# A change to a kernel

A Trainium2 kernel in Tile. Each change is traced through the code before it is run; then its result is given, and at the end why.

## The inputs

The reference program's inputs, by name, type and shape:

~~~text
L0_attn_x: float32 [16, 256, 128]
L0_attn_Wq: float32 [128, 128]
L0_attn_bq: float32 [128]
L0_attn_Wk: float32 [128, 32]
L0_attn_bk: float32 [32]
L0_attn_Wv: float32 [128, 32]
L0_attn_bv: float32 [32]
L0_attn_Wo: float32 [128, 128]
L0_attn_bo: float32 [128]
L0_attn_g1: float32 [128]
L0_attn_b1: float32 [128]
L0_attn_Wf1: float32 [128, 512]
L0_attn_bf1: float32 [512]
L0_attn_Wf2: float32 [512, 128]
L0_attn_bf2: float32 [128]
L0_attn_g2: float32 [128]
L0_attn_b2: float32 [128]
L0_ffn_gate_w: float32 [8, 128]
L0_ffn_w1: float32 [8, 448, 128]
L0_ffn_w2: float32 [8, 128, 448]
L0_ffn_w3: float32 [8, 448, 128]
~~~

## The kernel

This version passes the check below.

~~~python
from contextlib import ExitStack, contextmanager
import numpy as np
import concourse.bass as bass
import concourse.tile as tile
from concourse import mybir
from concourse._compat import with_exitstack
from concourse.bass import ts
from concourse.masks import make_identity
F32 = mybir.dt.float32
BF16 = mybir.dt.bfloat16
F16 = mybir.dt.float16
I32 = mybir.dt.int32
AF = mybir.ActivationFunctionType
ALU = mybir.AluOpType
AX = mybir.AxisListType
B, T, D = 16, 256, 128
H, KVH, HD = 16, 4, 8
GRP = H // KVH
WIN = 32
DFF = 512
E, F = 8, 448
EPS = 1e-5
JITTER2 = 0.02
NEG = -(2.0**100)
BELOW_ALL = -3e38
P = 128
R = 2
NB = B // R
BT = R * T // P
NU = 2
UT = NB // NU * BT
SB = T // WIN
GD = KVH * HD
KEYS = 2 * WIN
NFC = 4
FT = F - 3 * P
NDF = DFF // P
NTOK = B * T
TT = NTOK // P
TOP = 2
NSLOT = TOP * TT + E - 1
SG = 4
ROW = D + 2
WEXP = 2 * F + NFC * D
WQ, WK, WKS, WV = 0, 256, 320, 384
NW = 416
COLS = ["g1", "b1", "g2", "b2"]
def _packs(*groups):
    out = []
    for g in groups:
        parts, c0 = {}, 0
        for name, *shape in g:
            parts[name] = (c0, shape)
            c0 += int(np.prod(shape))
        out.append({"parts": parts, "width": c0})
    return out
PACKS = _packs(
    [
        ("gate", 32), ("cols", len(COLS)), ("first", E), ("lower", P), ("tile_start", NSLOT),
        ("keep", E * UT), ("spare", NSLOT), ("lanes", P), ("numbers", TT),
    ],
    [("wall", NW), ("tabq", T), ("cosk", T), ("sink", T), ("qbias", 7), ("kmask", 2 * KVH)],
    [("oh", P), ("mk", 6 * P)],
    [("wo", GRP, D), ("bo", D), ("bf2", D), ("wf1", DFF), ("bf1", NDF), ("wf2", NDF, D)],
)
@with_exitstack
def attn_moe_kernel(ctx: ExitStack, tc: tile.TileContext, a: dict, out: bass.AP):
    nc = tc.nc
    const = ctx.enter_context(tc.tile_pool(name="const", bufs=1))
    sb = ctx.enter_context(tc.tile_pool(name="sb", bufs=2))
    sm = ctx.enter_context(tc.tile_pool(name="sm", bufs=3))
    dram = ctx.enter_context(tc.tile_pool(name="dram", bufs=1, space=bass.MemoryType.DRAM))
    pa = ctx.enter_context(tc.tile_pool(name="pa", bufs=5, space=bass.MemoryType.PSUM))
    ph = ctx.enter_context(tc.tile_pool(name="ph", bufs=2, space=bass.MemoryType.PSUM))
    py = ctx.enter_context(tc.tile_pool(name="py", bufs=1, space=bass.MemoryType.PSUM))
    def bc(ap, axis, n):
        shape = list(ap.shape)
        shape.insert(axis, n)
        return ap.unsqueeze(axis).to_broadcast(shape)
    def bank(name):
        return pa.tile([P, 512], F32, tag="pa", name=name)
    def half(r):
        return slice(64 * r, 64 * r + 64)
    def quarter(r):
        return slice(32 * r, 32 * r + 32)
    x_blk = a["x"].rearrange("b t d -> (b t) d").rearrange("(n c p) d -> n p c d", c=BT, p=P)
    out_blk = out[0:NTOK].rearrange("(n c p) d -> n p c d", c=BT, p=P)
    packs = {}
    def pack(k, where):
        t = where.tile(
            [P, PACKS[k]["width"]], F32, tag="pr" if where is sb else f"pack{k}", name=f"pack{k}",
            bufs=3 if where is sb else 1,
        )
        nc.sync.dma_start(t, a[f"pack{k}"])
        for name, (c0, shape) in PACKS[k]["parts"].items():
            v = t[:, c0 : c0 + int(np.prod(shape))]
            if len(shape) == 2:
                v = v.rearrange("p (a b) -> p a b", b=shape[1])
            packs[name] = v
    xs = [sb.tile([P, BT, D], F32, tag="x", name=f"x_{n}", bufs=NB) for n in range(NB)]
    for n in range(NB):
        nc.sync.dma_start(xs[n], x_blk[n])
        if n == 1:
            pack(0, const)
    pack(1, const)
    pack(2, sb)
    pack(3, const)
    gate, cols, first, lower = (packs[k] for k in ("gate", "cols", "first", "lower"))
    tile_start, keep, spare = (packs[k] for k in ("tile_start", "keep", "spare"))
    numbers = packs["numbers"]
    wall, tabq, cosk, sink = (packs[k] for k in ("wall", "tabq", "cosk", "sink"))
    qbias, kmask = packs["qbias"], packs["kmask"]
    wo, bo, bf2 = packs["wo"], packs["bo"], packs["bf2"]
    wf1, bf1, wf2 = packs["wf1"], packs["bf1"], packs["wf2"]
    ident = const.tile([P, P], F32, tag="ident", name="ident")
    make_identity(nc, ident)
    ones = const.tile([P, P], F32, tag="ones", name="ones")
    nc.vector.memset(ones, 1.0)
    eps = const.tile([P, 2], F32, tag="eps", name="eps")
    nc.vector.memset(eps[:, 0:1], EPS)
    nc.vector.memset(eps[:, 1:2], EPS * EPS)
    power = const.tile([P, BT], F32, tag="power", name="power")
    nc.vector.memset(power, -0.5)
    def col(name):
        k = COLS.index(name)
        return cols[:, k : k + 1]
    table = dram.tile([NTOK, ROW], F32, tag="table", name="table")
    adds = [
        nc.sync.dma_start(
            out.rearrange("(c p) d -> p c d", p=P), bc(bf2, 1, TT + 1)
        )
    ]
    def add(i):
        tc.add_manual_dep(
            i.ins, adds[-1].ins.name,
            mybir.DependencyInfo(mybir.DependencyClass.Sync, mybir.DependencyReason.DATA),
            reason="they may share rows",
        )
        adds.append(i)
    def stats(src, n, name):
        st = sm.tile([P, n, 6], F32, tag=f"ln_st{n}", name=f"st_{name}")
        mv = sm.tile([P, n, 2], F32, tag=f"ln_mv{n}", name=f"mv_{name}")
        for t in range(n):
            nc.vector.bn_stats(st[:, t, :], src(t))
        for t in range(n):
            nc.vector.bn_aggr(mv[:, t, :], st[:, t, :])
        return mv
    def small(n, tag, name):
        return sm.tile([P, n], F32, tag=f"ln_{tag}{n}", name=f"{tag}_{name}")
    def behind(*found):
        stack = ExitStack()
        for i in found:
            stack.enter_context(tc.issue_after(i))
        return stack
    @contextmanager
    def in_order():
        traced = nc.cur_bb.bb.instructions
        ahead = traced[-1]
        yield
        start = next(k for k in reversed(range(len(traced))) if traced[k] is ahead) + 1
        for i in traced[start:]:
            e = i.engine
            if e not in (mybir.EngineType.PE, mybir.EngineType.DVE, mybir.EngineType.Activation):
                continue
            if e in ends:
                tc.add_manual_dep(
                    i, ends[e].name,
                    mybir.DependencyInfo(
                        mybir.DependencyClass.NoSync, mybir.DependencyReason.DATA
                    ),
                    reason="in_order",
                )
            ends[e] = i
    ends = {}
    def normed(dst, src, scale, shift, name):
        rows = sb.tile([P, BT, D], F32, tag="rows", name=f"rows_{name}", bufs=4)
        for t in range(BT):
            nc.scalar.activation(
                rows[:, t, :], src(t), AF.Identity,
                bias=shift[:, t : t + 1], scale=scale[:, t : t + 1],
            )
        yield
        pt = bank(f"pt_{name}")
        for t in range(BT):
            nc.tensor.transpose(pt[:, ts(t, P)], rows[:, t, :], ident)
        nc.scalar.copy(dst, pt)
    sg = const.tile([P, TT], F32, tag="sg", name="sg")
    counts = const.tile([P, NU, E], F32, tag="counts", name="counts")
    hots = const.tile([P, TOP, TT, E], F32, tag="hots", name="hots")
    places = const.tile([P, TT, E], F32, tag="places", name="places")
    number_of = const.tile([P, TT], F16, tag="number_of", name="number_of")
    found_at = {}
    nT = [None] * NB
    xns, norm, routed = {}, {}, {}
    def tokens(n):
        return lambda t: xs[n][:, t, :]
    def moments(u):
        n = UT
        st = sm.tile([P, n, 6], F32, tag="st_all", name=f"st_{u}", bufs=2)
        for t in range(n):
            nc.vector.bn_stats(st[:, t, :], xs[(u * UT + t) // BT][:, t % BT, :])
            if t == BT - 1:
                yield
        m2 = sm.tile([P, n], F32, tag="m2", name=f"m2_{u}", bufs=2)
        dv = sm.tile([P, 2, n], F32, tag="dv", name=f"dv_{u}", bufs=2)
        d, v = dv[:, 0], dv[:, 1]
        nc.vector.tensor_tensor(d, st[:, :, 1], st[:, :, 4], ALU.subtract)
        nc.vector.tensor_tensor(v, st[:, :, 2], st[:, :, 5], ALU.add)
        nc.vector.tensor_tensor(d, d, d, ALU.mult)
        nc.vector.scalar_tensor_tensor(v, d, D / 4.0, v, ALU.mult, ALU.add)
        roots = sm.tile([P, 2, n], F32, tag="roots", name=f"roots_{u}", bufs=2)
        nc.scalar.activation(roots[:, 0], v, AF.Sqrt, bias=eps[:, 0:1], scale=1.0 / D)
        nc.scalar.activation(roots[:, 1], v, AF.Sqrt, bias=eps[:, 1:2], scale=(1.0 + EPS) / D)
        nc.vector.tensor_tensor(m2, st[:, :, 1], st[:, :, 4], ALU.add)
        yield
        r = const.tile([P, 2, n], F32, tag=f"r{u}", name=f"r_{u}")
        nc.vector.reciprocal(r, roots)
        sh = const.tile([P, 2, n], F32, tag=f"sh{u}", name=f"sh_{u}")
        nc.vector.scalar_tensor_tensor(sh, bc(m2, 1, 2), -0.5, r, ALU.mult, ALU.mult)
        norm[u] = r, sh
        yield
        nc.vector.tensor_tensor(sg[:, ts(u, n)], roots[:, 1], r[:, 0], ALU.mult)
    def norm_on(eng, dst, src, scale, shift):
        if eng is nc.scalar:
            nc.scalar.activation(dst, src, AF.Identity, bias=shift, scale=scale)
        else:
            eng.tensor_scalar(dst, src, scale, shift, ALU.mult, ALU.add)
    def rows_in(u, some, eng):
        r, sh = norm[u]
        if u not in xns:
            xns[u] = sb.tile([P, UT, ROW], F32, tag="xn", name=f"xn_{u}", bufs=NU)
        for t in some:
            norm_on(
                eng, xns[u][:, t, 0:D], xs[(u * UT + t) // BT][:, t % BT, :],
                r[:, 0, t : t + 1], sh[:, 0, t : t + 1],
            )
    def turn(n, engines):
        u, k = divmod(n, NB // NU)
        r, sh = norm[u]
        rows = sb.tile([P, BT, D], F32, tag="rows", name=f"rows_n{n}", bufs=4)
        for t in range(BT):
            c = BT * k + t
            norm_on(
                engines[t], rows[:, t, :], xs[n][:, t, :], r[:, 1, c : c + 1], sh[:, 1, c : c + 1]
            )
        yield
        pt = bank(f"pt_n{n}")
        for t in range(BT):
            nc.tensor.transpose(pt[:, ts(t, P)], rows[:, t, :], ident)
        nT[n] = sb.tile([P, BT * P], F32, tag="nT", name=f"nT_{n}", bufs=NB)
        nc.scalar.copy(nT[n], pt)
        yield
        if k == 0:
            routed[u] = bank(f"pgt_{u}")
        nc.tensor.matmul(routed[u][quarter(k), :], lhsT=gate, rhs=nT[n], start=True, stop=True)
    def by_token(u):
        g = sb.tile([P, BT * P], F32, tag="gT", name=f"g_{u}", bufs=5)
        nc.scalar.copy(g, routed[u])
        pg = ph.tile([P, BT, NB // NU, 32], F32, tag="ph", name=f"pg_{u}")
        for t in range(BT):
            nc.tensor.transpose(pg[:, t].rearrange("p k e -> p (k e)"), g[:, ts(t, P)], ident)
        routed[u] = pg
    def tmp(shape, tag, name, dt=F32):
        return sm.tile([P, *shape], dt, tag=f"r_{tag}", name=f"{tag}_{name}", bufs=NU)
    def route(u):
        pg = routed.pop(u)
        s, dif, ex, fac = (
            v[:, k] for v in (
                sb.tile([P, 2, TOP, UT, E], F32, tag="pT", name=f"{name}_{u}", bufs=6)
                for name in ("s", "ex")
            ) for k in range(2)
        )
        few = sb.tile([P, 4, UT * E], F32, tag="pT", name=f"few_{u}", bufs=6)
        key, mag = (few[:, k].rearrange("p (t e) -> p t e", e=E) for k in (0, 1))
        both, cum = (few[:, k].rearrange("p (e t) -> p e t", t=UT) for k in (2, 3))
        nc.vector.tensor_tensor(
            s[:, 0].rearrange("p (k t) e -> p k t e", t=BT),
            pg.rearrange("p t k e -> p k t e")[:, :, :, 0:E],
            bc(sg[:, ts(u, UT)].rearrange("p (k t) -> p k t", t=BT), 3, E), ALU.mult,
        )
        top = tmp([TOP, UT], "top", u)
        hot = hots[:, :, ts(u, UT), :]
        kmx = tmp([TOP, UT], "kmx", u)
        for c in range(TOP):
            nc.vector.tensor_reduce(top[:, c], s[:, c], AX.X, ALU.max)
            nc.vector.tensor_tensor(key, s[:, c], bc(top[:, c], 2, E), ALU.is_equal)
            nc.vector.tensor_tensor(key, key, bc(first, 1, UT), ALU.mult)
            nc.vector.tensor_reduce(kmx[:, c], key, AX.X, ALU.max)
            nc.vector.tensor_tensor(hot[:, c], key, bc(kmx[:, c], 2, E), ALU.is_equal)
            if c == 0:
                nc.vector.scalar_tensor_tensor(
                    s[:, 1], hot[:, 0], BELOW_ALL, s[:, 0], ALU.mult, ALU.add
                )
        nc.vector.tensor_tensor(
            both, hot[:, 0].rearrange("p t e -> p e t"), hot[:, 1].rearrange("p t e -> p e t"),
            ALU.add,
        )
        pp = ph.tile([P, 2, E * UT], F32, tag="ph", name=f"pplace_{u}")
        for k, w in ((0, lower), (1, ones)):
            nc.tensor.matmul(
                pp[:, k], lhsT=w, rhs=both.rearrange("p e t -> p (e t)"), start=True, stop=True
            )
        yield
        nc.gpsimd.tensor_tensor(dif, bc(top, 3, E), s, ALU.subtract)
        nc.scalar.activation(ex, dif, AF.Exp, scale=-1.0)
        yield
        flat = cum.rearrange("p e t -> p (e t)")
        nc.vector.tensor_tensor_scan(flat, keep, pp[:, 1], 0.0, ALU.mult, ALU.add)
        nc.vector.tensor_copy(counts[:, u], cum[:, :, UT - 1])
        nc.vector.tensor_tensor(flat, flat, pp[:, 1], ALU.subtract)
        if u:
            nc.vector.tensor_tensor(cum, cum, bc(counts[:, 0], 2, UT), ALU.add)
        nc.vector.tensor_tensor(
            places[:, ts(u, UT), :].rearrange("p t e -> p e t"), cum,
            pp[:, 0].rearrange("p (e t) -> p e t", t=UT), ALU.add,
        )
        big = sb.tile([P, TOP, UT, E], F32, tag="rope", name=f"big_{u}", bufs=3)
        nc.vector.tensor_tensor(big, hot, bc(places[:, ts(u, UT), :], 1, TOP), ALU.mult)
        at_f = tmp([TOP, UT], "at_f", u)
        nc.vector.tensor_reduce(at_f, big, AX.X, ALU.add)
        at_i = tmp([2, TOP, UT], "at_i", u, I32)
        nc.vector.tensor_copy(at_i[:, 0], at_f)
        nc.vector.tensor_scalar(at_i[:, 1], at_i[:, 0], P - 1, None, ALU.bitwise_and)
        nc.vector.tensor_scalar(at_i[:, 0], at_i[:, 0], 7, None, ALU.logical_shift_right)
        at = const.tile([P, 2, TOP, UT], F16, tag=f"at{u}", name=f"at_{u}")
        nc.vector.tensor_copy(at, at_i)
        found_at[u] = at
        yield
        nc.vector.scalar_tensor_tensor(mag, s[:, 0], -1.0, s[:, 0], ALU.mult, ALU.max)
        nc.vector.tensor_tensor(fac, bc(mag, 1, TOP), bc(top, 3, E), ALU.max)
        nc.vector.scalar_tensor_tensor(fac, fac, JITTER2, dif, ALU.mult, ALU.is_ge)
        nc.gpsimd.tensor_tensor(ex, ex, fac, ALU.mult)
        yield
        gw = tmp([TOP, UT], "gw", u)
        nc.vector.tensor_reduce(gw, ex, AX.X, ALU.add)
        nc.vector.tensor_scalar(gw, gw, 2.0, None, ALU.mult)
        nc.vector.reciprocal(gw, gw)
        xn = xns[u]
        nc.vector.tensor_copy(xn[:, :, D], gw[:, 1])
        nc.vector.tensor_tensor(xn[:, :, D + 1], gw[:, 0], gw[:, 1], ALU.subtract)
        nc.sync.dma_start(table[ts(u, UT * P), :].rearrange("(t p) d -> p t d", p=P), xn)
    own = const.tile([P, NSLOT], I32, tag="own", name="own")
    first_of = const.tile([P, NSLOT], F32, tag="first_of", name="first_of")
    token = const.tile([P, NSLOT], I32, tag="token", name="token")
    row = const.tile([P, NSLOT], I32, tag="row", name="row")
    lane = {}
    ramp = sb.tile([P, P, UT], F16, tag="pr", name="ramp", bufs=3)
    def in_lanes(u):
        lane[u] = v = sb.tile([P, TOP, P, UT], F16, tag="pr", name=f"lane_{u}", bufs=3)
        for c in range(TOP):
            nc.vector.tensor_tensor(v[:, c], ramp, bc(found_at[u][:, 1, c], 1, P), ALU.is_equal)
    def slots():
        count = tmp([E], "count", 0, I32)
        whole = tmp([E], "whole", 0)
        nc.vector.tensor_tensor(whole, counts[:, 0], counts[:, 1], ALU.add)
        nc.vector.tensor_scalar(count, whole, float(P - 1), None, ALU.add)
        nc.vector.tensor_scalar(count, count, 7, None, ALU.logical_shift_right)
        nc.vector.tensor_copy(whole, count)
        end = tmp([E], "end", 0)
        nc.vector.tensor_tensor_scan(end, ones[:, 0:E], whole, 0.0, ALU.mult, ALU.add)
        base = tmp([E], "base", 0)
        nc.vector.tensor_tensor(base, end, whole, ALU.subtract)
        for u in range(NU):
            big = sb.tile([P, TOP, UT, E], F32, tag="rope", name=f"base_{u}", bufs=3)
            nc.vector.tensor_tensor(
                big, hots[:, :, ts(u, UT), :], bc(bc(base, 1, UT), 1, TOP), ALU.mult
            )
            at = tmp([TOP, UT], "tile", u)
            nc.vector.tensor_reduce(at, big, AX.X, ALU.add)
            nc.vector.tensor_tensor(found_at[u][:, 0], found_at[u][:, 0], at, ALU.add)
        yield
        found = py.tile([P, TOP, NSLOT], F32, tag="py", name="found")
        for c in range(TOP):
            for u in range(NU):
                v = sb.tile([P, NSLOT, UT], F16, tag="gT", name=f"tile_{u}_{c}", bufs=5)
                nc.vector.tensor_tensor(
                    v, ramp[:, 0:NSLOT], bc(found_at[u][:, 0, c], 1, NSLOT), ALU.is_equal
                )
                nc.vector.tensor_tensor(
                    v, v, bc(number_of[:, ts(u, UT)], 1, NSLOT), ALU.mult
                )
                for t in range(UT):
                    nc.tensor.matmul(
                        found[:, c], lhsT=lane[u][:, c, :, t], rhs=v[:, :, t],
                        start=(u == 0 and t == 0), stop=(u == NU - 1 and t == UT - 1),
                    )
        past = sb.tile([P, NSLOT, E], F32, tag="gT", name="past", bufs=5)
        nc.vector.tensor_tensor(past, bc(tile_start, 2, E), bc(end, 1, NSLOT), ALU.is_ge)
        own_f = tmp([NSLOT], "own_f", 0)
        nc.vector.tensor_reduce(own_f, past, AX.X, ALU.add)
        nc.vector.tensor_scalar(own, own_f, float(E - 1), None, ALU.min)
        tokens_of(found)
    def tokens_of(found):
        sum_f = tmp([NSLOT], "sum_f", 0)
        nc.vector.tensor_copy(sum_f, found[:, 1])
        nc.vector.tensor_tensor(sum_f, found[:, 0], sum_f, ALU.add)
        nc.vector.scalar_tensor_tensor(token, sum_f, 0.0, sum_f, ALU.is_gt, ALU.subtract)
        nc.vector.tensor_scalar(token, token, NTOK - 1, None, ALU.bitwise_and)
        empty = tmp([NSLOT], "empty", 0)
        nc.vector.scalar_tensor_tensor(empty, sum_f, 0.0, spare, ALU.is_equal, ALU.mult)
        nc.vector.tensor_tensor(row, token, empty, ALU.add)
        nc.vector.tensor_scalar(first_of, found[:, 0], 0.0, None, ALU.not_equal)
    def number(src, high, why):
        return nc.values_load(
            src, engines=[mybir.EngineType.SP], min_val=0, max_val=high,
            skip_runtime_bounds_check_because=why,
        )
    class Experts:
        def __init__(self):
            self.group, self.w, self.xT, self.th, self.it, self.ready = {}, {}, {}, {}, {}, []
            self.its = [
                const.tile([P, NFC, P], F32, tag=f"it{k}", name=f"it_{k}") for k in range(2)
            ]
            for it in self.its:
                nc.vector.memset(it[FT:P, 3], 0.0)
        def fetch(self, j):
            if j >= NSLOT:
                return
            g, c = divmod(j, SG)
            if c == 0:
                self.group[g] = sb.tile([P, SG, ROW], F32, tag="slx", name=f"slx_{g}", bufs=3)
            nc.gpsimd.indirect_dma_start(
                out=self.group[g][:, c, :],
                out_offset=None,
                in_=table[:, :],
                in_offset=bass.IndirectOffsetOnAxis(ap=token[:, j : j + 1], axis=0),
            )
        def notes(self, g):
            s = self.group[g]
            n = min(SG, NSLOT - g * SG)
            wt = sm.tile([P, SG], F32, tag="wt", name=f"wt_{g}")
            nc.vector.tensor_tensor(
                wt[:, 0:n], first_of[:, g * SG : g * SG + n], s[:, 0:n, D + 1], ALU.mult
            )
            nc.vector.tensor_tensor(wt[:, 0:n], wt[:, 0:n], s[:, 0:n, D], ALU.add)
            self.group[g] = s, wt
        def weights(self, j):
            e = number(own[0:1, j : j + 1], E - 1, "a count of at most E, with a minimum taken")
            w = sb.tile([P, WEXP], F32, tag="wexp", name=f"w_{j}", bufs=3)
            nc.sync.dma_start(w, a["wexp"][bass.ds(e, 1)].rearrange("o p f -> (o p) f"))
            self.w[j] = w
        def rows(self, j):
            px = py.tile([P, P], F32, tag="py", name=f"pxs_{j}")
            nc.tensor.transpose(px, self.group[j // SG][0][:, j % SG, 0:D], ident)
            xT = sb.tile([P, P], F32, tag="slxT", name=f"slxT_{j}")
            nc.scalar.copy(xT, px)
            self.xT[j] = xT
        def up(self, j, k):
            n = NFC - k
            p1 = ph.tile([P, n, P], F32, tag="ph", name=f"p{k}_{j}")
            for c in range(n):
                nc.tensor.matmul(
                    p1[:, c, :], lhsT=self.w[j][:, ts(NFC * k + c, P)], rhs=self.xT[j],
                    start=True, stop=True,
                )
            if k == 0:
                th = sb.tile([P, NFC, P], F32, tag="th", name=f"th_{j}")
                nc.scalar.activation(th, p1, AF.Tanh, scale=0.5)
                self.last = nc.vector.scalar_tensor_tensor(th, th, 1.0, p1, ALU.add, ALU.mult)
                self.th[j] = th
                self.it[j] = it = self.its[j % len(self.its)]
                nc.vector.tensor_tensor(it[0:FT, 3], p1[FT:P, 3], th[0:FT, 3], ALU.mult)
            else:
                nc.vector.tensor_tensor(
                    self.it[j][:, 0:3], p1, self.th.pop(j)[:, 0:3], ALU.mult
                )
        def down(self, j):
            wt = self.group[j // SG][1]
            c0 = j % SG
            w, it = self.w.pop(j), self.it.pop(j)
            yp = py.tile([P, D], F32, tag="py", name=f"yp_{j}")
            for c in range(NFC):
                nc.tensor.matmul(
                    yp, lhsT=it[:, c, :], rhs=w[:, 2 * F + c * D : 2 * F + (c + 1) * D],
                    start=(c == 0), stop=(c == NFC - 1),
                )
            y = sb.tile([P, D], F32, tag="sly", name=f"sly_{j}", bufs=4)
            nc.scalar.mul(y, yp, wt[:, c0 : c0 + 1])
            self.ready.append((j, y))
        def send(self):
            if not self.ready:
                return
            j, y = self.ready.pop(0)
            add(
                nc.gpsimd.indirect_dma_start(
                    out=out[:, :],
                    out_offset=bass.IndirectOffsetOnAxis(ap=row[:, j : j + 1], axis=0),
                    in_=y,
                    in_offset=None,
                    compute_op=ALU.add,
                )
            )
        def begin(self):
            for j in range(3):
                self.weights(j)
            for j in range(2 * SG):
                self.fetch(j)
        def stream(self):
            self.notes(0)
            self.rows(0)
            for j in range(NSLOT):
                g = j // SG
                self.send()
                self.fetch(j + 2 * SG)
                if j % SG == SG - 2 and (g + 1) * SG < NSLOT:
                    with tc.issue_after(self.last.ins):
                        self.notes(g + 1)
                self.up(j, 0)
                if j + 1 < NSLOT:
                    self.rows(j + 1)
                self.up(j, 1)
                if j:
                    self.down(j - 1)
                if 0 < j and j + 2 < NSLOT:
                    self.weights(j + 2)
                yield
            self.down(NSLOT - 1)
            while self.ready:
                self.send()
            yield
    wallg = const.tile([P, NW], F32, tag="wallg", name="wallg")
    bias = const.tile([P, 7], F32, tag="bias", name="bias")
    bo2 = const.tile([P, 2, D], F32, tag="bo2", name="bo2")
    wf1g = const.tile([P, DFF], F32, tag="wf1g", name="wf1g")
    bf1g = const.tile([P, NDF], F32, tag="bf1g", name="bf1g")
    ohb = const.tile([P, P], BF16, tag="ohb", name="ohb")
    mkb = const.tile([P, 6 * P], BF16, tag="mkb", name="mkb")
    def fold():
        nc.vector.tensor_scalar(wallg, wall, col("g1"), None, ALU.mult)
        nc.vector.tensor_copy(ohb, packs["oh"])
        nc.vector.tensor_copy(mkb, packs["mk"])
        yield
        pb = bank("pbias")
        for k in range(6):
            for r in range(R):
                nc.tensor.matmul(
                    pb[half(r), k : k + 1], lhsT=wall[:, 64 * k : 64 * k + 64], rhs=col("b1"),
                    start=True, stop=True,
                )
        nc.tensor.matmul(
            pb[0:GD, 6:7], lhsT=wall[:, WV : WV + GD], rhs=col("b1"), start=True, stop=True
        )
        yield
        nc.vector.tensor_tensor(bias[:, 0:6], pb[:, 0:6], qbias[:, 0:6], ALU.add)
        nc.vector.tensor_tensor(bias[0:GD, 6:7], pb[0:GD, 6:7], qbias[0:GD, 6:7], ALU.add)
        yield
        bvr = sb.tile([GD, P], F32, tag="bvr", name="bvr", bufs=1)
        nc.vector.tensor_scalar(bvr, ones[0:GD, :], bias[0:GD, 6:7], None, ALU.mult)
        po = bank("pbo")
        for j in range(GRP):
            nc.tensor.matmul(
                po[:, 0:D], lhsT=bvr, rhs=wo[0:GD, j, :], start=(j == 0), stop=(j == GRP - 1)
            )
        nc.vector.tensor_tensor(bo2, bc(po[:, 0:D], 1, 2), bc(bo, 1, 2), ALU.add)
        nc.vector.tensor_scalar(wf1g, wf1, col("g2"), None, ALU.mult)
        pf = bank("pbf")
        for c in range(NDF):
            nc.tensor.matmul(
                pf[:, c : c + 1], lhsT=wf1[:, ts(c, P)], rhs=col("b2"), start=True, stop=True
            )
        nc.vector.tensor_tensor(bf1g, pf[:, 0:NDF], bf1, ALU.add)
    last = {}
    class Block:
        def __init__(self, n):
            self.n = n
            self.pr, self.rz, self.pT = {}, {}, {}
        def seq(self, r):
            return nT[self.n][:, ts(r, T)]
        def scores(self, i2):
            ps = [bank(f"ps_{self.n}_{i2}_{r}") for r in range(R)]
            for r in range(R):
                nc.tensor.matmul(
                    ps[r], lhsT=ohb[half(r), :], rhs=mkb[half(r), 256 * (i2 > 0) :][:, 0:512],
                    start=True, stop=False,
                )
            for s in range(2):
                i = 2 * i2 + s
                c0 = 0 if i else P
                for r in range(R):
                    last["PE"] = nc.tensor.matmul(
                        ps[r][:, 2 * P * s + c0 : 2 * P * (s + 1)],
                        lhsT=self.qb[half(r), i].rearrange("p j q -> p (j q)"),
                        rhs=self.kb[half(r), max(i - 1, 0) : i + 1].rearrange("p c g k -> p (c g k)"),
                        start=False, stop=(s == 1),
                    )
            self.ps = getattr(self, "ps", {})
            self.ps[i2] = ps
        def weights(self, i2):
            for r, ps in enumerate(self.ps.pop(i2)):
                if i2 == 0:
                    self.pr[r] = sb.tile(
                        [P, SB, 2, KVH, WIN], F32, tag="pr", name=f"pr_{self.n}_{r}", bufs=3
                    )
                v = ps.rearrange("p (s c g k) -> p s c g k", s=2, c=2, g=KVH)
                mx = sm.tile([P, 2, KVH], F32, tag="mx", name=f"mx_{self.n}_{i2}_{r}")
                nc.vector.tensor_reduce(mx, v.rearrange("p s c g k -> p s g c k"), AX.XY, ALU.max)
                to = self.pr[r][:, 2 * i2 : 2 * i2 + 2]
                for s in range(2):
                    last["DVE"] = nc.vector.tensor_tensor(
                        to[:, s], v[:, s], bc(bc(mx[:, s], 1, 2), 3, WIN), ALU.subtract
                    )
                last["ACT"] = nc.scalar.activation(to, to, AF.Exp)
        def divide(self, r, h, eng):
            v = self.pr[r][:, 4 * h : 4 * h + 4]
            z = sm.tile([P, 4, KVH], F32, tag="z", name=f"z_{self.n}_{r}_{h}")
            nc.vector.tensor_reduce(z, v.rearrange("p i c g k -> p i g c k"), AX.XY, ALU.add)
            nc.vector.reciprocal(z, z)
            for i in range(4):
                eng.tensor_tensor(v[:, i], v[:, i], bc(bc(z[:, i], 1, 2), 3, WIN), ALU.mult)
        def turned(self, r, i2, eng):
            pp = bank(f"ppt_{self.n}_{r}_{i2}")
            for s in range(2):
                for c in range(2):
                    nc.tensor.transpose(
                        pp[:, ts(2 * s + c, P)],
                        self.pr[r][:, 2 * i2 + s, c].rearrange("p g k -> p (g k)"), ident,
                    )
            t = sb.tile([P, 2, 2, P], F32, tag="pT", name=f"pT_{self.n}_{r}_{i2}", bufs=6)
            v = pp.rearrange("p (s c q) -> p s c q", s=2, c=2)
            if eng is nc.scalar:
                nc.scalar.copy(t, v)
            else:
                nc.vector.tensor_copy(t, v)
            self.pT[r, i2] = t
        def values(self, h):
            po = bank(f"po_{self.n}_{h}")
            todo = [(i, c) for i in range(4 * h, 4 * h + 4) for c in (1, 0) if i - 1 + c >= 0]
            for k, (i, c) in enumerate(todo):
                for r in range(R):
                    nc.tensor.matmul(
                        po[quarter(r), ts(i - 4 * h, P)],
                        lhsT=self.vb[:, i - 1 + c, quarter(r)],
                        rhs=self.pT[r, i // 2][:, i % 2, c, :],
                        start=(k == 0), stop=(k == len(todo) - 1),
                    )
            nc.scalar.copy(
                self.oT[:, :, ts(h, P)].rearrange("p j (i q) -> p i j q", q=WIN),
                po[0 : R * GD].rearrange("p (i j q) -> p i j q", j=GRP, q=WIN),
            )
        def front(self):
            n = self.n
            pk, pv = bank(f"pk_{n}"), bank(f"pv_{n}")
            for c0, w0 in ((0, WK), (T, WKS)):
                for r in range(R):
                    nc.tensor.matmul(
                        pk[half(r), c0 : c0 + T], lhsT=wallg[:, w0 : w0 + 64], rhs=self.seq(r),
                        start=True, stop=True,
                    )
            for r in range(R):
                nc.tensor.matmul(
                    pv[quarter(r), 0:T], lhsT=wallg[:, WV : WV + GD], rhs=self.seq(r),
                    start=True, stop=True,
                )
            yield
            pq = []
            for j2 in range(GRP // 2):
                pq.append(bank(f"pq_{n}_{j2}"))
                for jj in range(2):
                    w0 = WQ + 64 * (2 * j2 + jj)
                    for r in range(R):
                        nc.tensor.matmul(
                            pq[j2][half(r), ts(jj, T)], lhsT=wallg[:, w0 : w0 + 64],
                            rhs=self.seq(r), start=True, stop=True,
                        )
                if j2 == (n == 0):
                    c = sb.tile([P, T], F32, tag="rope", name=f"kc_{n}", bufs=3)
                    nc.vector.scalar_tensor_tensor(
                        c, pk[:, 0:T], bias[:, 4:5], cosk, ALU.add, ALU.mult
                    )
                    s = sb.tile([P, T], F32, tag="rope", name=f"ks_{n}", bufs=3)
                    nc.vector.scalar_tensor_tensor(
                        s, pk[:, T : 2 * T], bias[:, 5:6], sink, ALU.add, ALU.mult
                    )
                    k = sb.tile([P, T], F32, tag="rope", name=f"k_{n}", bufs=3)
                    nc.vector.tensor_tensor(k, c, s, ALU.add)
                    self.kb = kb = sb.tile([P, SB, KVH, WIN], F32, tag="kb", name=f"kb_{n}")
                    for g in range(KVH):
                        nc.scalar.mul(
                            kb[:, :, g, :], k.rearrange("p (i k) -> p i k", k=WIN),
                            kmask[:, g : g + 1],
                        )
                    vd = sb.tile([R * GD, SB, KVH, WIN], F32, tag="vd", name=f"vd_{n}", bufs=1)
                    for g in range(KVH):
                        nc.scalar.mul(
                            vd[:, :, g, :],
                            pv[0 : R * GD, 0:T].rearrange("p (i k) -> p i k", k=WIN),
                            kmask[0 : R * GD, KVH + g : KVH + g + 1],
                        )
                yield
            self.qb = qb = sb.tile([P, SB, GRP, WIN], F32, tag="qb", name=f"qb_{n}")
            for j in range(GRP):
                nc.vector.scalar_tensor_tensor(
                    qb[:, :, j, :], pq[j // 2][:, ts(j % 2, T)].rearrange("p (i q) -> p i q", q=WIN),
                    bias[:, j : j + 1], tabq.rearrange("p (i q) -> p i q", q=WIN),
                    ALU.add, ALU.mult,
                )
            pt = bank(f"pvt_{n}")
            for i in range(SB):
                nc.tensor.transpose(
                    pt[:, ts(i, R * GD)], vd[:, i].rearrange("p g k -> p (g k)"),
                    ident[0 : R * GD, 0 : R * GD],
                )
            self.vb = sb.tile([P, SB, R * GD], F32, tag="vb", name=f"vb_{n}")
            nc.scalar.copy(self.vb, pt.rearrange("p (i c) -> p i c", c=R * GD))
            yield
            self.scores(0)
            yield
            for i2 in range(1, SB // 2):
                self.scores(i2)
                self.weights(i2 - 1)
                yield
                if i2 == 3:
                    for r in range(R):
                        self.divide(r, 0, nc.gpsimd)
            self.weights(SB // 2 - 1)
            yield
            for r in range(R):
                self.divide(r, 1, nc.vector)
            yield
        def back(self):
            n = self.n
            xb = xs[n]
            self.oT = sb.tile([R * GD, GRP, T], F32, tag="oT", name=f"oT_{n}", bufs=1)
            for h in range(2):
                for i2 in (2 * h, 2 * h + 1):
                    self.turned(0, i2, nc.scalar)
                    self.turned(1, i2, nc.scalar)
                    yield
                self.values(h)
                yield
            px = [bank(f"px_{n}_{r}") for r in range(R)]
            for r in range(R):
                nc.tensor.matmul(
                    px[r][:, 0 : 2 * D], lhsT=ones[32 * r : 32 * r + 1, :],
                    rhs=bo2[32 * r : 32 * r + 1].rearrange("p c d -> p (c d)"),
                    start=True, stop=False,
                )
            for h in range(2):
                for j in range(GRP):
                    for r in range(R):
                        nc.tensor.matmul(
                            px[r][:, ts(h, D)], lhsT=self.oT[quarter(r), j, ts(h, P)],
                            rhs=wo[quarter(r), j, :], start=False,
                            stop=(h == 1 and j == GRP - 1),
                        )
            x2 = sb.tile([P, BT, D], F32, tag="x2", name=f"x2_{n}")
            for r in range(R):
                t0 = BT * (n % (NB // NU)) + 2 * r
                nc.vector.tensor_tensor(
                    x2[:, 2 * r : 2 * r + 2, :],
                    px[r][:, 0 : 2 * D].rearrange("p (c d) -> p c d", d=D),
                    xns[n * NU // NB][:, t0 : t0 + 2, 0:D], ALU.add,
                )
            nc.gpsimd.tensor_tensor(xb, xb, x2, ALU.add)
            yield
            mv = stats(lambda t: x2[:, t, :], BT, f"c{n}")
            rs = small(BT, "rs", n)
            ve = small(BT, "ve", n)
            nc.vector.tensor_scalar(ve, mv[:, :, 1], EPS, None, ALU.add)
            nc.gpsimd.tensor_tensor(rs, ve, power, ALU.pow)
            yield
            sh = small(BT, "shc", n)
            nc.vector.scalar_tensor_tensor(sh, mv[:, :, 0], -1.0, rs, ALU.mult, ALU.mult)
            hT = sb.tile([P, BT * P], F32, tag="hT", name=f"hT_{n}", bufs=1)
            yield from normed(hT, lambda t: x2[:, t, :], rs, sh, f"f{n}")
            yield
            gT = []
            for c in range(NDF):
                pf = bank(f"pf_{n}_{c}")
                nc.tensor.matmul(pf, lhsT=wf1g[:, ts(c, P)], rhs=hT, start=True, stop=True)
                t = sb.tile([P, 512], F32, tag="gT", name=f"gT_{n}_{c}", bufs=5)
                nc.scalar.activation(t, pf, AF.Gelu, bias=bf1g[:, c : c + 1])
                gT.append(t)
            yield
            pf = bank(f"pff_{n}")
            for t in range(BT):
                for c in range(NDF):
                    nc.tensor.matmul(
                        pf[:, ts(t, D)], lhsT=gT[c][:, ts(t, P)], rhs=wf2[:, c, :],
                        start=(c == 0), stop=(c == NDF - 1),
                    )
            nc.vector.tensor_tensor(xb, pf.rearrange("p (c d) -> p c d", d=D), xb, ALU.add)
            done.append((state["step"], n))
            yield
    def finish(late):
        while done and done[0][0] + late <= state["step"]:
            n = done.pop(0)[1]
            add(nc.gpsimd.dma_start(out=out_blk[n], in_=xs[n], accum_op=ALU.add))
    BUSY, AHEAD, RATE = 48, 5, 2.45
    def attention():
        blocks = [Block(n) for n in range(NB)]
        for n in range(NB + 1):
            streams = []
            if n:
                streams.append(blocks[n - 1].back())
            if n < NB:
                streams.append(blocks[n].front())
            while streams:
                for g in list(streams):
                    if next(g, g) is g:
                        streams.remove(g)
                    else:
                        yield n
    att = attention()
    state = {"step": 0, "n": 0}
    done = []
    def go(k):
        for _ in range(k):
            if next(att, att) is att:
                return
            state["n"] += 1
    with tc.manual_schedule(engines={mybir.EngineType.SP, mybir.EngineType.Pool}):
        experts = Experts()
        routes = [route(u) for u in range(NU)]
        parts = [moments(u) for u in range(NU)]
        turns = []
        folds, finding = fold(), slots()
        act, dve, pool = nc.scalar, nc.vector, nc.gpsimd
        pool.tensor_copy(number_of, numbers)
        with in_order():
            busy = bank("busy")
            for _ in range(BUSY):
                nc.tensor.matmul(busy[:, 0:P], lhsT=ones, rhs=ones, start=True, stop=True)
            next(parts[0])
            next(parts[0])
            next(parts[1])
            next(parts[0])
            for n in range(NB + 2):
                if n < NB:
                    turns.append(
                        turn(n, (act, pool, pool, pool) if n < NB // NU else (dve, dve, pool, pool))
                    )
                    next(turns[n])
                if n == 1:
                    next(parts[1])
                    next(parts[1])
                    next(parts[0], None)
                    next(parts[1], None)
                if 1 <= n <= NB:
                    next(turns[n - 1])
                if n >= 2:
                    next(turns[n - 2], None)
                if n == NB // NU + 1:
                    by_token(0)
            by_token(1)
            next(routes[0])
            next(routes[0])
            pool.tensor_copy(ramp, bc(packs["lanes"], 2, UT))
            next(folds)
            next(routes[1])
            rows_in(0, range(0, 8), act)
            next(routes[1])
            rows_in(0, range(8, UT), act)
            rows_in(1, range(0, 8), act)
            next(folds)
            go(2)
            next(routes[0])
            next(routes[1])
            next(finding)
            next(routes[0])
            next(routes[1])
            rows_in(1, range(8, UT), pool)
            in_lanes(0)
            next(routes[0], None)
            next(routes[1], None)
            in_lanes(1)
            next(finding, None)
            next(folds)
        experts.begin()
        with behind(*ends.values()):
            go(AHEAD - 2)
            next(folds, None)
        steps = experts.stream()
        with behind(*(i.ins for i in last.values())):
            next(steps)
        for j, _ in enumerate(steps, 1):
            state["step"] = j
            finish(2)
            go(int((j + 1) * RATE) - int(j * RATE))
        go(1000)
        finish(0)
def _shape_constants():
    dims = HD // 2
    theta = (1.0 / 10000.0 ** (np.arange(dims, dtype=np.float32) / dims)).astype(np.float32)
    ang = np.outer(np.arange(T, dtype=np.float32), theta).astype(np.float32)
    p = np.arange(P)
    d = p % HD
    cos = np.cos(ang)[:, d % dims].T
    sin = np.sin(ang)[:, d % dims].T * np.where(d < dims, -1.0, 1.0)[:, None]
    plain = (p % 64 < GD)[:, None]
    scale = 1.0 / np.sqrt(np.float32(HD))
    group = (p % GD) // HD
    own = group[:, None] == np.arange(KVH)
    row = (p % 64)[:, None]
    key = np.arange(KEYS)[None, :]
    valid = (key <= row + WIN) & (key > row)
    def by_strip(v):
        v = np.where(v, 0.0, NEG).reshape(P, 2, 1, WIN)
        return np.broadcast_to(v, (P, 2, KVH, WIN)).reshape(P, -1) * (row < WIN)
    mk = [by_strip(valid & (key >= WIN)), by_strip(valid), by_strip(valid)]
    tok = np.arange(TT)[None, :] * P + p[:, None]
    c = {
        "tabq": np.where(plain, cos, sin),
        "cosk": cos,
        "sink": sin,
        "kmask": np.concatenate([own * scale, own], axis=1),
        "mk": np.concatenate(mk, axis=1),
        "oh": row == np.arange(P)[None, :] % WIN,
        "first": np.broadcast_to(E - np.arange(E), (P, E)),
        "lower": np.triu(np.ones((P, P)), 1),
        "tile_start": np.broadcast_to(np.arange(NSLOT), (P, NSLOT)),
        "keep": np.broadcast_to(np.tile(np.arange(UT) > 0, E), (P, E * UT)),
        "spare": np.broadcast_to(NTOK + p[:, None], (P, NSLOT)),
        "lanes": np.broadcast_to(p, (P, P)),
        "numbers": np.where(tok == 0, 1, np.where(tok <= NTOK // 2, -tok, NTOK + 1 - tok)),
    }
    return {k: np.ascontiguousarray(v, dtype=np.float32) for k, v in c.items()}
def _laid_out(i):
    def swap(w):
        return w.reshape(-1, w.shape[-1] // HD, 2, HD // 2)[:, :, ::-1].reshape(w.shape)
    def heads(w):
        both = np.stack([w, swap(w)], axis=1).reshape(-1, 2, KVH, GRP, HD)
        return both.transpose(0, 3, 1, 2, 4).reshape(-1, 2 * H * HD)
    def twice(w):
        return np.concatenate([w, w], axis=1)
    def rows(v):
        return np.tile(v.reshape(-1, 64).T, (R, 1))
    i = {k.split("_", 2)[2]: np.asarray(v) for k, v in i.items()}
    bq, bk, bv = i["bq"][None], i["bk"][None], i["bv"][None]
    wo = i["Wo"].reshape(KVH, GRP, HD, D).transpose(0, 2, 1, 3).reshape(GD, GRP, D)
    return {
        "x": i["x"],
        "gate": np.pad(i["gate_w"].T, ((0, 0), (0, 32 - E))),
        "wall": np.concatenate(
            [heads(i["Wq"]), twice(i["Wk"]), twice(swap(i["Wk"])), i["Wv"]], axis=1
        ),
        "cols": np.stack([i["g1"], i["b1"], i["g2"], i["b2"]], axis=1),
        "qbias": np.concatenate(
            [rows(heads(bq)), rows(twice(bk)), rows(twice(swap(bk))), rows(twice(bv))], axis=1
        ),
        "wo": np.tile(wo, (P // GD, 1, 1)),
        "bo": np.broadcast_to(i["bo"], (P, D)),
        "wf1": i["Wf1"],
        "bf1": i["bf1"].reshape(NDF, P).T,
        "wf2": i["Wf2"].reshape(NDF, P, D).transpose(1, 0, 2),
        "bf2": np.broadcast_to(i["bf2"], (P, D)),
        "wexp": np.concatenate(
            [
                i["w1"].transpose(0, 2, 1),
                np.roll(i["w3"].transpose(0, 2, 1), FT, axis=2),
                np.pad(i["w2"].transpose(0, 2, 1), ((0, 0), (0, NFC * P - F), (0, 0)))
                .reshape(E, NFC, P, D).transpose(0, 2, 1, 3).reshape(E, P, NFC * D),
            ],
            axis=2,
        ),
    }
def kernel(**inputs):
    import concourse.bacc as _bacc
    import concourse.tile as _tile
    from concourse.bass_utils import run_bass_kernel_spmd as _run
    nc = _bacc.Bacc("TRN2", target_bir_lowering=False, num_devices=1)
    arrays, args = {}, {}
    named = {**_laid_out(inputs), **_shape_constants()}
    for k, g in enumerate(PACKS):
        named[f"pack{k}"] = np.concatenate(
            [np.asarray(named.pop(n), np.float32).reshape(P, -1) for n in g["parts"]], axis=1
        )
    for name, v in named.items():
        v = np.ascontiguousarray(v)
        arrays[f"in_{name}_dram"] = v
        args[name] = nc.dram_tensor(
            f"in_{name}_dram", v.shape, mybir.dt.from_np(v.dtype), kind="ExternalInput"
        ).ap()
    out = nc.dram_tensor("out_0_dram", (NTOK + P, D), F32, kind="ExternalOutput").ap()
    with _tile.TileContext(nc) as tc:
        attn_moe_kernel(tc, args, out)
    r = _run(nc, [arrays], core_ids=[0])
    return r.results[0]["out_0_dram"][:NTOK].reshape(B, T, D)
~~~

## The check

Each version is built for the chip and then run in the instruction-level simulator with its race detector on. The run must end, and the outputs must be finite and agree with the reference within bounds. A version can fail by a data race, a semaphore race, a deadlock, NaN or inf, wrong values, a read of memory that it has not written, or a refusal by the build. The simulator fills memory that was never written with NaN and refuses most reads of bytes that still belong to an earlier tile. Tile gives a tile its slot at its first write; tiles of one tag take their slots in the order in which the code first writes them, while other ready work may be reordered; a deadlock over slots is found when the kernel is built. The race detector takes semaphore waits and drains, with what follows from them, as order. Queue order serves between TensorE's matmuls and transposes, except in the row-tile case below; on another engine it does not order a compute instruction's write after an earlier compute instruction's read, whatever the distance. It also counts as data races, when nothing orders them, two engines on one PSUM bank and 32-partition quadrant, reads included; two matmuls from different row tiles of one tiling mode into one bank and quadrant; and two Pool instructions in which different Q7 cores both read or both write the same 16 partitions, the cores being counted from each operand's start partition. A wait on an engine's compute instruction covers its earlier compute instructions. Most reads of SBUF or PSUM bytes last written under another tensor's name are refused, padding included.

## Change 1, to the kernel above

~~~diff
--- before.py
+++ after.py
@@ -175,9 +175,9 @@
     def normed(dst, src, scale, shift, name):
         rows = sb.tile([P, BT, D], F32, tag="rows", name=f"rows_{name}", bufs=4)
         for t in range(BT):
-            nc.scalar.activation(
-                rows[:, t, :], src(t), AF.Identity,
-                bias=shift[:, t : t + 1], scale=scale[:, t : t + 1],
+            norm_on(
+                nc.vector if t % 2 else nc.scalar, rows[:, t, :], src(t),
+                scale[:, t : t + 1], shift[:, t : t + 1],
             )
         yield
         pt = bank(f"pt_{name}")
@@ -520,7 +520,7 @@
             yield
     wallg = const.tile([P, NW], F32, tag="wallg", name="wallg")
     bias = const.tile([P, 7], F32, tag="bias", name="bias")
-    bo2 = const.tile([P, 2, D], F32, tag="bo2", name="bo2")
+    bo2 = const.tile([P, D], F32, tag="bo2", name="bo2")
     wf1g = const.tile([P, DFF], F32, tag="wf1g", name="wf1g")
     bf1g = const.tile([P, NDF], F32, tag="bf1g", name="bf1g")
     ohb = const.tile([P, P], BF16, tag="ohb", name="ohb")
@@ -551,7 +551,7 @@
             nc.tensor.matmul(
                 po[:, 0:D], lhsT=bvr, rhs=wo[0:GD, j, :], start=(j == 0), stop=(j == GRP - 1)
             )
-        nc.vector.tensor_tensor(bo2, bc(po[:, 0:D], 1, 2), bc(bo, 1, 2), ALU.add)
+        nc.vector.tensor_tensor(bo2, po[:, 0:D], bo, ALU.add)
         nc.vector.tensor_scalar(wf1g, wf1, col("g2"), None, ALU.mult)
         pf = bank("pbf")
         for c in range(NDF):
@@ -607,36 +607,29 @@
             nc.vector.reciprocal(z, z)
             for i in range(4):
                 eng.tensor_tensor(v[:, i], v[:, i], bc(bc(z[:, i], 1, 2), 3, WIN), ALU.mult)
-        def turned(self, r, i2, eng):
+        def turned(self, r, i2):
             pp = bank(f"ppt_{self.n}_{r}_{i2}")
-            for s in range(2):
-                for c in range(2):
-                    nc.tensor.transpose(
-                        pp[:, ts(2 * s + c, P)],
-                        self.pr[r][:, 2 * i2 + s, c].rearrange("p g k -> p (g k)"), ident,
-                    )
-            t = sb.tile([P, 2, 2, P], F32, tag="pT", name=f"pT_{self.n}_{r}_{i2}", bufs=6)
-            v = pp.rearrange("p (s c q) -> p s c q", s=2, c=2)
-            if eng is nc.scalar:
-                nc.scalar.copy(t, v)
-            else:
-                nc.vector.tensor_copy(t, v)
+            k0 = 0 if i2 else 1
+            for k in range(k0, 4):
+                nc.tensor.transpose(
+                    pp[:, ts(k, P)],
+                    self.pr[r][:, 2 * i2 + k // 2, k % 2].rearrange("p g k -> p (g k)"), ident,
+                )
+            t = sb.tile([P, 4, P], F32, tag="pT", name=f"pT_{self.n}_{r}_{i2}", bufs=6)
+            nc.scalar.copy(t[:, k0:], pp[:, P * k0 :].rearrange("p (k q) -> p k q", q=P))
             self.pT[r, i2] = t
         def values(self, h):
-            po = bank(f"po_{self.n}_{h}")
+            if h == 0:
+                self.po = bank(f"po_{self.n}")
             todo = [(i, c) for i in range(4 * h, 4 * h + 4) for c in (1, 0) if i - 1 + c >= 0]
             for k, (i, c) in enumerate(todo):
                 for r in range(R):
                     nc.tensor.matmul(
-                        po[quarter(r), ts(i - 4 * h, P)],
+                        self.po[quarter(2 * h + r), ts(i - 4 * h, P)],
                         lhsT=self.vb[:, i - 1 + c, quarter(r)],
-                        rhs=self.pT[r, i // 2][:, i % 2, c, :],
+                        rhs=self.pT[r, i // 2][:, 2 * (i % 2) + c, :],
                         start=(k == 0), stop=(k == len(todo) - 1),
                     )
-            nc.scalar.copy(
-                self.oT[:, :, ts(h, P)].rearrange("p j (i q) -> p i j q", q=WIN),
-                po[0 : R * GD].rearrange("p (i j q) -> p i j q", j=GRP, q=WIN),
-            )
         def front(self):
             n = self.n
             pk, pv = bank(f"pk_{n}"), bank(f"pv_{n}")
@@ -716,40 +709,40 @@
             yield
             for r in range(R):
                 self.divide(r, 1, nc.vector)
+            t0 = BT * (n % (NB // NU))
+            self.xn = xns[n * NU // NB][:, t0 : t0 + BT, 0:D]
+            nc.gpsimd.tensor_tensor(self.xn, self.xn, bc(bo2, 1, BT), ALU.add)
             yield
         def back(self):
             n = self.n
             xb = xs[n]
-            self.oT = sb.tile([R * GD, GRP, T], F32, tag="oT", name=f"oT_{n}", bufs=1)
             for h in range(2):
                 for i2 in (2 * h, 2 * h + 1):
-                    self.turned(0, i2, nc.scalar)
-                    self.turned(1, i2, nc.scalar)
+                    self.turned(0, i2)
+                    self.turned(1, i2)
                     yield
                 self.values(h)
                 yield
+            oT = sb.tile([P, GRP, P], F32, tag="oT", name=f"oT_{n}", bufs=1)
+            nc.scalar.copy(
+                oT.rearrange("p j (i q) -> p i j q", q=WIN),
+                self.po.rearrange("p (i j q) -> p i j q", j=GRP, q=WIN),
+            )
             px = [bank(f"px_{n}_{r}") for r in range(R)]
-            for r in range(R):
-                nc.tensor.matmul(
-                    px[r][:, 0 : 2 * D], lhsT=ones[32 * r : 32 * r + 1, :],
-                    rhs=bo2[32 * r : 32 * r + 1].rearrange("p c d -> p (c d)"),
-                    start=True, stop=False,
-                )
-            for h in range(2):
-                for j in range(GRP):
+            for j in range(GRP):
+                for h in range(2):
                     for r in range(R):
                         nc.tensor.matmul(
-                            px[r][:, ts(h, D)], lhsT=self.oT[quarter(r), j, ts(h, P)],
-                            rhs=wo[quarter(r), j, :], start=False,
+                            px[r][:, ts(h, D)], lhsT=oT[quarter(2 * h + r), j, :],
+                            rhs=wo[quarter(2 * h + r), j, :], start=(h == 0 and j == 0),
                             stop=(h == 1 and j == GRP - 1),
                         )
             x2 = sb.tile([P, BT, D], F32, tag="x2", name=f"x2_{n}")
             for r in range(R):
-                t0 = BT * (n % (NB // NU)) + 2 * r
                 nc.vector.tensor_tensor(
                     x2[:, 2 * r : 2 * r + 2, :],
                     px[r][:, 0 : 2 * D].rearrange("p (c d) -> p c d", d=D),
-                    xns[n * NU // NB][:, t0 : t0 + 2, 0:D], ALU.add,
+                    self.xn[:, 2 * r : 2 * r + 2], ALU.add,
                 )
             nc.gpsimd.tensor_tensor(xb, xb, x2, ALU.add)
             yield
~~~

### Trace

1. Hunks in order.
- `normed`: odd `t` moves from ScalarE to VectorE through `norm_on`; tile `rows`, tag "rows".
- `bo2` shrinks from [P,2,D] to [P,D]; its write in `fold` becomes `po[:, 0:D] + bo`.
- `turned`: `pT` becomes [P,4,P]; for `i2 == 0` transpose k=0 and its copy are skipped.
- `values`: one bank `self.po` for both `h`, output at `quarter(2*h+r)`; the per-`h` copy goes.
- `front`: a new Pool add of `bo2` into `xns[...]`, in place.
- `back`: `oT` becomes [P,GRP,P], one copy; the bias matmuls go; the `px` loop becomes j, h, r with `lhsT=oT[quarter(2*h+r), j, :]` and `rhs=wo[quarter(2*h+r), j, :]`; `x2` reads `self.xn`.

2. `normed`. `norm_on` is defined later in the enclosing function, before any generator runs. The VectorE arm computes `src*scale + shift` with two fp32 [P,1] scalars, all operands from partition 0. This equals the Identity activation. The transposes read `rows[:, t, :]`, and Tile generates the waits on both writers. Closed.

3. `turned` and the skipped part. For `i2=0`: k=1,2,3 are transposed into columns 128..511, and the copy reads `pp[:, 128:]` into `t[:, 1:]`. Is `t[:, 0]` of that tile read? Index 0 means i=0, c=0, and `todo` keeps only `i - 1 + c >= 0`, which drops (0,0). For `i2=1`: k=0..3 map to (i,c) = (2,0),(2,1),(3,0),(3,1), and the reader's `2*(i%2)+c` gives 0,1,2,3. The mappings agree, and the size per slot is unchanged at 2 KiB.

4. `values`. h=0 writes quadrants 0 and 1, h=1 quadrants 2 and 3, columns `ts(i-4h, P)`. The first matmul per r has `start=True`. The Trainium skill, "PSUM — Partial Sum Buffer", states that this clears the written-bits of the bank only on the quadrants the matmul writes, so h=1 leaves the results of h=0 alone. For h=0, `todo` is (0,1),(1,1),(1,0),(2,1),(2,0),(3,1),(3,0): each i overwrites on its first matmul, where bits are clear, and adds on its second. All four quadrants by 512 columns are written before the copy. `lhsT=self.vb[:, ..., quarter(r)]` spans 128 partitions, so every matmul here uses the same row tile; only the column tile differs. The page allows column tiles to share a bank on disjoint partitions.

5. Slots of tag "pa", `bufs=5`. `self.po` now lives from `values(0)` until the copy after `values(1)`. Could that starve the ring? Interleaving `back(n-1)` and `front(n)` round by round:
- round 1: ppt, ppt; pk, pv.
- round 2: ppt, ppt; pq0, after which, for n>0, the readers of pk and pv are traced.
- round 3: po; pq1. Held: pq0, po, pq1.
- round 4: two ppt, making five, each freed by its own copy; then the `qb` writes free pq0 and pq1; pvt.
- round 5: two ppt; ps(0) twice. Held: po and two ps.
- round 6: `values(1)`; ps(1) twice, making five; `weights(0)` frees ps(0).
- round 7: the `oT` copy frees po; px twice beside ps(1) twice.
No allocation needs a release that the code writes later, provided a freed slot serves the next tile as the free-pool description has it. The peak is five.

6. Order of `bo2`. It is written in the fourth segment of `fold`, at `next(folds, None)` after `go(AHEAD - 2)`, when five steps of `front(0)` are traced. The new Pool add stands before the last yield of `front`, the tenth. So the write is traced first and Tile orders the read behind it.

7. The add into `xns`. Who else reads those bytes? The DMA `nc.sync.dma_start(table[...], xn)` in `route`, traced inside `in_order()`, long before. The add is a write after that read, tracked by Tile, so `table` keeps the rows without bias. Columns 0:D were written by `rows_in` for all t. For n=0: `xns[0]`, t 0..3; n=3: `xns[0]`, t 12..15; n=7: `xns[1]`, t 12..15. Each range is added to once. Operands are SBUF and start at partition 0, so each Q7 core stays on its own 16 partitions, also against the neighbouring Pool instructions (`divide`, `xb + x2`), which start at 0 as well. The value `px + (xn + bo2)` equals the old `(bo2 + px) + xn` up to rounding.

8. The `oT` layout. Partition 32·(2h+r)+gd holds sequence r, half h; the free side is (j, i, q) with 128 tokens per j. The old `oT[quarter(r), j, ts(h,P)]` held the same numbers. `wo` is tiled `P // GD` = 4 times over partitions, so `wo[quarter(2h+r)]` holds the same weights. Size falls from 4 KiB to 2 KiB per partition.

9. Written-bits in `px`. For r fixed: (j=0,h=0) has `start=True`, clears the bank on four quadrants and writes columns 0..127. (j=0,h=1) finds columns 128..255 clear and overwrites. j=1..3 add. The values are right if the matmuls run one after another.

10. Row tiles in `px`. The contraction is 32 partitions, and the row tile follows the start partition of `lhsT` and `rhs`, as the Trainium skill, "TensorE: Matmul & The Clock Gate", states. For j=0 the issue order is:
- h=0, r=0: row 0, bank `px[0]`, columns 0..127.
- h=0, r=1: row 32, bank `px[1]`, columns 0..127.
- h=1, r=0: row 64, bank `px[0]`, columns 128..255.
- h=1, r=1: row 96, bank `px[1]`, columns 128..255.
j=1 to j=3 repeat this. Before the change `px[r]` was written only from `quarter(r)`, one row tile per bank, which is the purpose of the two banks. Now `px[0]` takes rows 0 and 64 in alternation and `px[1]` rows 32 and 96. Every output covers 128 partitions, so all four quadrants are shared.

11. What orders the row-0 and row-64 matmuls into `px[0]`? Both are TensorE instructions. Tile gives such a pair queue order only, and the check accepts queue order except across row tiles. No semaphore wait or drain is printed between them; their only input waits are on the single `oT` copy and on `wo`, both earlier than the first of the sixteen. The PSUM page warns that different row tiles cannot access one bank at once, that software must synchronise them, and that separate columns in the same bank and quadrant still collide. All four share one tiling mode, 32 rows by 128 columns. This is the conflict the detector counts, and it arises at the third matmul of the loop in `back(0)`.

12. Build legality. Start partition 96 is used for `lhsT`, `rhs` and the `values` output; the TensorE page lists 0/32/64/96 as tile positions, and operand starts match. `x2` takes one PSUM input. No printed line gives a reason for refusal.

13. Weighing. Layouts, written-bits, the skipped transpose and the `xns` add close. The slot peak of five is tight but shows no cycle, so a build deadlock is a small residual chance. The row-tile conflict in `px[0]` and `px[1]` is present on every schedule, in every block, and is met in block 0 before any output is compared. The forecast is a data race on a PSUM bank.

Verdict before the run: it fails with a data race (chance of passing: 5 in 100).

### Result

The version failed with a data race.

~~~text
PsumBankConflict: PSUM bank conflict (core 0): PE WRITE(px_0_0_1334) and the earlier PE WRITE(px_0_0_1334) both use PSUM bank 4, partitions 0-31, and nothing orders them: the earlier instruction is PE instruction #503 and engine PE is only synchronized with PE instructions through #499. PSUM collision: two Tensor Engine matmuls from different row tiles (stationary operands at SBUF partitions 0 and 64, tiling mode 32x128) write the same PSUM bank quadrant (partitions 0-127 and 0-127) without ordering. The PE array runs different row tiles of one tiling mode concurrently; on trn2 this is NRT error 1004 (PSUM_COLLISION) at 4 or more fp32 columns per matmul and silently wrong sums at 1-2 columns.
Prior Instruction I-1336 :  PE Matmult wait:S[Activation_49]>=104 out=[dt.float32@px_0_0_1334_set:[[512, 128], [1, 128]]] in=[dt.float32@pack3_97_set:[[1796, 32], [1, 128]], dt.float32@oT_0_1332_set:[[512, 32], [1, 128]]] start_tensor_calc=True stop_tensor_calc=False tile_size=(32, 128) tile_position=(0, 0) 
Current Instruction I-1338 :  PE Matmult out=[dt.float32@px_0_0_1334_set+128:[[512, 128], [1, 128]]] in=[dt.float32@pack3_97_set+114944:[[1796, 32], [1, 128]], dt.float32@oT_0_1332_set+32768:[[512, 32], [1, 128]]] start_tensor_calc=False stop_tensor_calc=False tile_size=(32, 128) tile_position=(64, 0) 
~~~

## Trying a fix

Steps 10 and 11 found it: the matmuls I-1336 and I-1338 write `px_0_0_1334`, bank 4, from stationary partitions 0 and 64 in mode 32x128, unordered. `px[1]` has the same slip with 32 and 96. Each bank needs one row tile, within five slots.

~~~diff
--- before.py
+++ after.py
@@ -729,20 +729,18 @@
                 self.po.rearrange("p (i j q) -> p i j q", j=GRP, q=WIN),
             )
-            px = [bank(f"px_{n}_{r}") for r in range(R)]
-            for j in range(GRP):
-                for h in range(2):
+            x2 = sb.tile([P, BT, D], F32, tag="x2", name=f"x2_{n}")
+            for h in range(2):
+                px = [bank(f"px_{n}_{h}_{r}") for r in range(R)]
+                for j in range(GRP):
                     for r in range(R):
                         nc.tensor.matmul(
-                            px[r][:, ts(h, D)], lhsT=oT[quarter(2 * h + r), j, :],
-                            rhs=wo[quarter(2 * h + r), j, :], start=(h == 0 and j == 0),
-                            stop=(h == 1 and j == GRP - 1),
+                            px[r][:, 0:D], lhsT=oT[quarter(2 * h + r), j, :],
+                            rhs=wo[quarter(2 * h + r), j, :], start=(j == 0),
+                            stop=(j == GRP - 1),
                         )
-            x2 = sb.tile([P, BT, D], F32, tag="x2", name=f"x2_{n}")
-            for r in range(R):
-                nc.vector.tensor_tensor(
-                    x2[:, 2 * r : 2 * r + 2, :],
-                    px[r][:, 0 : 2 * D].rearrange("p (c d) -> p c d", d=D),
-                    self.xn[:, 2 * r : 2 * r + 2], ALU.add,
-                )
+                for r in range(R):
+                    nc.vector.tensor_tensor(
+                        x2[:, 2 * r + h, :], px[r][:, 0:D], self.xn[:, 2 * r + h], ALU.add
+                    )
             nc.gpsimd.tensor_tensor(xb, xb, x2, ALU.add)
             yield
~~~

Each `px` tile now takes four matmuls from one row tile, and a reused slot waits for the VectorE add that emptied it. Beside two held score banks, three slots serve four `px` tiles; the fourth can take the slot freed by an add already written, so no cycle is expected. The index `2 * r + h` keeps the token order. Remaining risk: a slot deadlock, or a second fault in the `xns` add or the shared `po` bank. Chance of passing: 85 in 100.

The patched version passed the check.

The pass confirms, in the simulator and not on a chip, that one row tile per `px` tile closes the conflict within five slots. It cures the fault: a slot changes row tile only after its bank has been read. The shared `self.po`, the single `oT` copy and the `xns` add stay. Given up are the two 256-column adds, now four of 128, and the freedom of the last `px` tile from an earlier add's release.

## Why change 1 failed

The rule comes from the message, and the Trainium skill, "PSUM — Partial Sum Buffer", agrees with it: matmuls from different row tiles of one tiling mode must not write one bank and quadrant unsynchronised, even at separate columns. Before the change `px[r]` was fed from `quarter(r)` alone, so queue order was enough. A chip would be harmed too: the page reports error 1004 at 4 or more fp32 columns, and these matmuls write 128 (not run on a chip).

The trace in hindsight. The forecast was right, and steps 10 and 11 decided it. Step 5 rested on how freed slots are reused. The failing version built and ran, so it had no slot deadlock, and the build accepted the operand starts of step 12.

The patched version keeps the changes of steps 2, 3, 4, 6, 7 and 8, so the final values under the shared `self.po` and the new `oT` layout have now been compared and agree within bounds. Step 9's reliance on clear bits in columns 128..255 of `px` is gone from the patched version: each `px` tile now starts its own group.

To carry over. When a change moves the start partition of matmul operands that span fewer than 128 partitions, list for each PSUM bank and quadrant the row tiles that write it. Writes from two row tiles of one tiling mode to one bank and quadrant, with only queue order between them, can collide, whatever their columns.
